# A change to a kernel

A Trainium2 kernel in raw Bass. Each change is traced through the code before it is run; then its result is given, and at the end why.

## The inputs

From the reference program:

~~~python
kernel_name = 'mk_decoder_preln_d1_seqx_r4_41ae4d'
~~~

The reference program's inputs, by name, type and shape:

~~~text
x: float32 [8, 512, 256]
ctx_1024: float32 [8, 64, 256]
mask_SxS2_ik1: int32 [512, 64]
L0_attn_w_q: float32 [16, 64, 256]
L0_attn_w_k: float32 [16, 64, 256]
L0_attn_w_v: float32 [16, 64, 256]
L0_attn_w_o: float32 [1024, 256]
L0_xattn_Wq: float32 [256, 256]
L0_xattn_bq: float32 [256]
L0_xattn_Wk: float32 [256, 256]
L0_xattn_bk: float32 [256]
L0_xattn_Wv: float32 [256, 256]
L0_xattn_bv: float32 [256]
L0_ffn_w1_w: float32 [1024, 256]
L0_ffn_w1_s: float32 [1024]
L0_ffn_w2_w: float32 [1024, 256]
L0_ffn_w2_s: float32 [1024]
L0_ffn_h1_w: float32 [1024, 1024]
L0_ffn_h1_s: float32 [1024]
L0_ffn_h2_w: float32 [1024, 1024]
L0_ffn_h2_s: float32 [1024]
L0_ffn_w3_w: float32 [256, 1024]
L0_ffn_w3_s: float32 [256]
~~~

## The kernel

This version passes the check below. Parts that the changes do not touch are left out, as marked.

~~~python
import concourse.bass as bass
from concourse import mybir
from contextlib import ExitStack
B, T, C, H = 8, 512, 256, 16
NT = 4
NEG = -1e30
EPS = 1e-5
NG, NP = B * H, B * H // 2
class Waits:
    def __init__(self, e):
        self.e, self.at = e, {}
    def wait_ge(self, sem, n):
# ... lines 13 to 36 stand in the diff
    o += [("consts",), ("ln", 0, 0), ("xload", 1), ("xk", 0), ("xk", 1), ("xt", 0, 0), ("xq", 0)]
    o += [("xv", w) for w in range(4)]
    j = 5
    for n, kind in ((0, "xs"), (2, "xe"), (2, "xpt"), (1, "xo"), (0, "ln"), (1, "xt"), (6, None)):
        for _ in range(n):
            o.append(("piece", j))
            j += 1
            if j == 9:
                o.append(("flag", 2))
        if kind in ("ln", "xt"):
            o.append((kind, 0, 1))
# ... lines 48 to 50 left out
    beside = {("w", 7): (("xt", 0),), ("h", 0): (("xq",),), ("h", 1): (("xs",), ("xe",)), ("h", 3): (("xpt",),),
# ... lines 52 to 95 left out
def program(nc, A, out):
    RMAX = bass.bass_isa.ReduceOp.max
    f32, f32r, i32 = mybir.dt.float32, mybir.dt.float32r, mybir.dt.int32
    ACT, ALU, AX = mybir.ActivationFunctionType, mybir.AluOpType, mybir.AxisListType
    root = ExitStack()
    x1_d = nc.dram_tensor("x1_scratch", (B, T, C), f32, kind="Internal").ap()
    x2_d = nc.dram_tensor("x2_scratch", (B, T, C), f32, kind="Internal").ap()
    h_d = nc.dram_tensor("h_scratch", (B, 8, 128, T), f32, kind="Internal").ap()
    x_in = A["x"].rearrange("b (t p) c -> b p t c", p=128)
    x1_v = x1_d.rearrange("b (t p) c -> b p t c", p=128)
    x2_v = x2_d.rearrange("b (t p) c -> b p t c", p=128)
    out_v = out.rearrange("b (t p) c -> b p t c", p=128)
    def sem(name):
        return root.enter_context(nc.semaphore(name))
    def sbf(cx, name, shape, dt=f32):
# ... lines 111 to 138 stand in the diff
    s1c = sbf(root, "s1c", [128, 4, 8])
    s3b = sbf(root, "s3b", [128, 256])
    hw = sbf(root, "hw", [128, 2, 8, 1024], f32r)
    rmax = [sbf(root, f"rmax{i}", [128, 16]) for i in range(2)]
    flag = [sbf(root, f"flag{i}", [128, 2]) for i in range(3)]
    XWq = sbf(root, "XWq", [128, 2, 2, 256], f32r)
    kT = sbf(root, "kT", [128, 2, 2, 512], f32r)
    vT = sbf(root, "vT", [128, 4, 2, 256], f32r)
    bqk = sbf(root, "bqk", [128, 2, 2])
    m01 = sbf(root, "m01", [128, 256])
    mneg = sbf(root, "mneg", [128, 256])
    xs = [sbf(root, f"xs{i}", [128, NT, 256]) for i in range(2)]
# ... lines 151 to 154 left out
    sf = sbf(root, "sf0", [128, 4, 64])
    pf = [sbf(root, f"pf{i}", [128, 4, 128]) for i in range(2)]
    pT = sbf(root, "pT0", [128, 2, 512], f32r)
    sm = sbf(root, "sm0", [128, NT, 9])
    st = sbf(root, "st0", [128, 12])
    gt = [sbf(root, f"gt{i}", [128, 512]) for i in range(2)]
    go = sbf(root, "go", [128, 1024])
    stg = sbf(root, "stg", [128, 1024])
    cx = ExitStack()
    XWk = sbf(cx, "XWk", [128, 2, 2, 256], f32r)
    XWv = sbf(cx, "XWv", [128, 2, 2, 256], f32r)
    ctr = sbf(cx, "ctr", [128, 2, 2, 512], f32r)
# ... lines 167 to 181 stand in the diff
    s_T, s_pthi, s_ptlo = sem("s_T"), sem("s_pthi"), sem("s_ptlo")
    s_av, s_ytmp, s_y = sem("s_av"), sem("s_ytmp"), sem("s_y")
    s_yhi, s_ylo = sem("s_yhi"), sem("s_ylo")
    s_o, s_xacc = sem("s_o"), sem("s_xacc")
    flat = lambda w, i: w[:, i, :, :].rearrange("p k f -> p (k f)")
    own = (slice(0, 64), slice(64, 128))
    OFF = {0: 0, 1: 512, 3: 896, 2: 1024}
# ... lines 189 to 203 stand in the diff
        kind = item[0]
        if kind == "xt":
            return s_xlo, 2 * item[1] + item[2] + 1
        if kind in "kq":
# ... lines 208 to 217 stand in the diff
            e.matmul(dst, whi, xlo, start=False, stop=False)
            return e.matmul(dst, wlo, xhi, start=False, stop=last)
        def beside(item):
            kind, bank = item[0], psum[Gbank[item]]
            if item in before:
                w.wait_ge(*side_done(before[item]))
            if kind == "xt":
                _, b, j = item
                w.wait_ge(s_const, 2)
                w.wait_ge(s_ln, 4 * b + 4)
                for t in range(NT):
                    m = e.transpose(bank[:, t * 128:t * 128 + 128], xn[:, t, j * 128:j * 128 + 128], ident[:, :])
                m.then_inc(s_xnT, 1)
            elif kind in "kq":
                P = item[1]
                b, fs = P // 8, slice(P % 8 * 128, P % 8 * 128 + 128)
                W, X = (Wk if kind == "k" else Wq), XTb[b % 2]
                w.wait_ge(s_alo, K_W if kind == "k" else Q_W)
                w.wait_ge(s_xlo, xT_done(b))
                for c in range(2):
                    m = mm3(bank[:, :], W[:, 0, c, fs], W[:, 1, c, fs], X[:, 0, c, :], X[:, 1, c, :], c == 0, c == 1)
                m.then_inc(s_qk, 1)
            elif kind == "v":
                _, Hf, t = item
                b, hh = divmod(Hf, 2)
                X, ts, fs = XTb[b % 2], slice(t * 128, t * 128 + 128), slice(hh * 512, hh * 512 + 512)
                w.wait_ge(s_alo, V_W)
                w.wait_ge(s_xlo, xT_done(b))
                for c in range(2):
# ... lines 247 to 252 stand in the diff
                w.wait_ge(s_ylo, 2 * Qr + 2)
                for t in (2 * tt, 2 * tt + 1):
                    o, ts = bank[:, t % 2 * 256:t % 2 * 256 + 256], slice(t * 128, t * 128 + 128)
                    for i in range(2):
                        P = 2 * Qr + i
# ... lines 258 to 332 stand in the diff
                _, b, j = item
# ... lines 334 to 347 stand in the diff
                w.wait_ge(s_av, 8 * (Hf - 1))
# ... lines 349 to 378 stand in the diff
        beside(("xt", 0, 1))
        beside(("k", 0))
        piece(2)
        piece(3)
        beside(("q", 0))
        piece(4)
        piece(5)
# ... lines 386 to 413 stand in the diff
        def piece(j):
# ... lines 415 to 428 stand in the diff
            w.wait_ge(s_ln, 4 * b + 1)
            for t in range(NT):
                m = e.bn_aggr(small[:, t, 6:8], small[:, t, 0:6])
            m.then_inc(s_ln, 1)
            w.wait_ge(s_ln, 4 * b + 2)
            e.tensor_scalar(small[:, :, 8:9], small[:, :, 7:8], EPS, None, ALU.add).then_inc(s_ln, 1)
        def ln_norm(b, t0):
# ... lines 436 to 442 stand in the diff
        def beside(item):
            kind, bank = item[0], psum[Gbank[item]]
            if kind == "xt":
                _, b, j = item
                w.wait_ge(s_xhi, 2 * b + j + 1)
# ... lines 448 to 495 stand in the diff
        ln_norm(0, 0)
        ln_norm(0, 2)
        piece(0)
        piece(1)
        beside(("xt", 0, 0))
        beside(("xt", 0, 1))
        beside(("k", 0))
        piece(2)
        piece(3)
        beside(("q", 0))
        piece(4)
        piece(5)
# ... lines 508 to 563 stand in the diff
            if P >= 4:
                w.wait_ge(s_o, 2 * ((P - 4) // 2) + 2)
# ... lines 566 to 577 stand in the diff
                        pattern=[[-1, 128]], channel_multiplier=1).then_inc(s_const, 1)
# ... lines 579 to 615 stand in the diff
    O2 = later_order()
    nth = {}
    for item in O2:
        nth[item] = len([i for i in nth if i[0] == item[0]])
    s_ld2 = [sem(f"s_ld2_{k}") for k in range(6)]
    s_hi2, s_lo2v, s_lo2p = sem("s_hi2"), sem("s_lo2v"), sem("s_lo2p")
    s_cld = [sem(f"s_cld{k}") for k in range(5)]
    s_m01, s_pz = sem("s_m01"), sem("s_pz")
    s_xs = [sem("s_xs0"), sem("s_xs1")]
    s_ln2, s_rstd2 = sem("s_ln2"), sem("s_rstd2")
# ... lines 626 to 679 left out
    for item in O2:
        if item[0] == "w":
            F += [("g", *item[1:]), ("u", *item[1:])]
        elif item[0] in ("h", "gh", "gout"):
            F.append(item)
        elif item[0] in ("xk", "xv", "xs", "xpt"):
            Xi.append(item)
        elif item[0] in ("xt", "xq", "xo"):
# ... lines 688 to 723 left out
    def pe_rest(e, w):
# ... lines 725 to 744 left out
        for item in O2:
# ... lines 746 to 839 left out
            elif kind == "gout":
                b, tt = a
# ... lines 842 to 856 left out
    def act_rest(e, w):
        def copy(dst, src):
            return e.activation(dst, src, ACT.Copy)
        for item in O2:
            kind, *a = item
            if kind == "piece":
                src, hi, lo, tile, k, _ = pieces[a[0]]
                w.wait_ge(s_ld2[k], ld_at[a[0]])
                copy(hi, tile).then_inc(s_hi2, 1)
            elif kind == "xk":
                w.wait_ge(s_xkf, a[0] + 1)
                copy(kT[:, 0, a[0], :], qf[a[0]][:, :]).then_inc(s_xkhi, 1)
            elif kind == "xv":
                w.wait_ge(s_xvf, a[0] + 1)
                copy(vT[:, a[0], 0, :], qf[a[0] % 2][:, 0:256]).then_inc(s_xvhi, 1)
            elif kind == "xt":
                b, which = a
                for j in range(2):
# ... lines 875 to 879 left out
                    copy(XTs[:, 0, j, :], bank2[(*item, j)][:, :]).then_inc(s_x2hi, 1)
            elif kind == "xq":
                b = a[0]
                for m in range(2):
                    w.wait_ge(s_xqf, 2 * b + m + 1)
                    w.wait_ge(s_xS, b)
                    copy(qT[:, 0, m, :], qf[m][:, :]).then_inc(s_xqhi, 1)
            elif kind == "xe":
# ... lines 888 to 892 left out
                for t in range(4):
                    i = e.activation(pf[b % 2][:, t, o:o + 64], sf[:, t, :], ACT.Exp, bias=st[:, t:t + 1], scale=1.0,
                                     accum_out=st[:, 4 + t:5 + t])
                i.then_inc(s_xe, 1)
            elif kind == "xpt":
# ... lines 898 to 900 left out
                copy(pT[:, 0, :], bank2[item][:, :]).then_inc(s_xphi, 1)
            elif kind == "w":
# ... lines 903 to 910 left out
                e.activation(gt[n % 2][:, :], bank2["g", b, m][:, :], ACT.Silu,
                             scale=s1c[:, 0, m:m + 1]).then_inc(s_silu, 1)
                if m not in POOL_HI:
# ... lines 914 to 920 left out
                    copy(Hb[:, 0, m, :], gt[n % 2][:, :]).then_inc(s_hhi[1], 1)
            elif kind == "h":
# ... lines 923 to 929 left out
                e.activation(go_[n % 2], bank2[item][:, :], ACT.Gelu, scale=s1c[:, 2, m:m + 1]).then_inc(s_gelu, 1)
            elif kind == "w3":
                w.wait_ge(s_wl3[a[0]], 16)
                w.wait_ge(s_xS, B)
                w.wait_ge(s_xo, 2 * B)
                copy(w3f[0][:, a[0] * 1024:a[0] * 1024 + 1024], stage3[a[0]]).then_inc(s_w3hi, 1)
            elif kind == "wsplit":
                m = a[0]
                w.wait_ge(s_wl3[m % 2], 16 * (m // 2 + 2))
                w.wait_ge(s_hid, 8 * (B - 1) + m + 1)
                copy(hw[:, 0, m, :], stage3[m % 2]).then_inc(s_w3hi, 1)
            elif kind == "gh":
# ... lines 942 to 945 left out
                if n < 2:
                    w.wait_ge(s_hlo, 8 * B)
                e.activation(gt[n % 2][:, :], bank2[item][:, :], ACT.Gelu,
                             scale=s1c[:, 3, m:m + 1]).then_inc(s_gelu2, 1)
# ... lines 950 to 952 left out
                else:
                    w.wait_ge(s_hid, 8 * B)
                copy(Hb[:, 0, m, :], gt[n % 2][:, :]).then_inc(s_ghi, 1)
    def dve_rest(e, w):
        def minus(dst, x, y):
            return e.tensor_tensor(dst, x, y.bitcast(f32), ALU.subtract)
# ... lines 959 to 964 left out
        for item in O2:
            kind, *a = item
            if kind == "piece":
                src, hi, lo, tile, k, on = pieces[a[0]]
                if on == "v":
                    w.wait_ge(s_hi2, a[0] + 1)
                    minus(lo, tile, hi).then_inc(s_lo2v, 1)
# ... lines 972 to 974 left out
            elif kind == "consts":
# ... lines 976 to 978 left out
                e.tensor_scalar(mneg[:, :], m01[:, :], 1.0, 1e9, ALU.subtract, ALU.mult).then_inc(s_m01, 1)
            elif kind == "ln":
                b, which = a
                at, x = ln_at(b, which), xs[0 if which or not b else 1]
# ... lines 983 to 991 left out
                w.wait_ge(s_ln2, at + 1)
# ... lines 993 to 995 left out
                w.wait_ge(s_ln2, at + 2)
                e.tensor_scalar(sm[:, :, 8:9], sm[:, :, 7:8], EPS, None, ALU.add).then_inc(s_ln2, 1)
# ... lines 998 to 1002 left out
            elif kind == "xk":
# ... lines 1004 to 1009 left out
                e.tensor_scalar(qf[m][:, :], bank2[item][:, :], bqk[:, 1, m:m + 1], None, ALU.add).then_inc(s_xkf, 1)
                w.wait_ge(s_xkhi, m + 1)
                minus(kT[:, 1, m, :], qf[m][:, :], kT[:, 0, m, :]).then_inc(s_xklo, 1)
            elif kind == "xv":
# ... lines 1014 to 1018 left out
                e.tensor_tensor(qf[i % 2][:, 0:256], bank2[item][:, 0:256], bvb, ALU.add).then_inc(s_xvf, 1)
                w.wait_ge(s_xvhi, i + 1)
                minus(vT[:, i, 1, :], qf[i % 2][:, 0:256], vT[:, i, 0, :]).then_inc(s_xvlo, 1)
            elif kind == "xt":
                b, which = a
                for j in range(2):
                    w.wait_ge(s_x2hi, xt_at(b, which) - 1 + j)
                    minus(XTs[:, 1, j, :], bank2[(*item, j)][:, :], XTs[:, 0, j, :]).then_inc(s_x2lo, 1)
            elif kind == "xq":
                b = a[0]
                for m in range(2):
# ... lines 1030 to 1035 left out
                    e.tensor_scalar(qf[m][:, :], bank2[(*item, m)][:, :], bqk[:, 0, m:m + 1], None,
                                    ALU.add).then_inc(s_xqf, 1)
            elif kind == "xs":
# ... lines 1039 to 1043 left out
                e.tensor_tensor(s4, bank2[item][:, 0:256], m01[:, :], ALU.mult).then_inc(s_xmask, 1)
                w.wait_ge(s_xmask, 3 * b + 1)
                e.tensor_tensor(s4, s4, mneg[:, :], ALU.add).then_inc(s_xmask, 1)
                w.wait_ge(s_xmask, 3 * b + 2)
                w.wait_ge(s_xn, 4 * b)
                e.tensor_reduce(st[:, 0:4], sf[:, :, :], AX.X, ALU.max, negate=True).then_inc(s_xmask, 1)
            elif kind == "xe":
                w.wait_ge(s_xe, a[0] + 1)
                e.reciprocal(st[:, 8:12], st[:, 4:8]).then_inc(s_xr, 1)
            elif kind == "xpt":
                w.wait_ge(s_xphi, a[0] + 1)
                minus(pT[:, 1, :], bank2[item][:, :], pT[:, 0, :]).then_inc(s_xplo, 1)
            elif kind == "xo":
                b = a[0]
                w.wait_ge(s_xs[0], 16 * (b + 2))
                for tt in range(2):
                    xv = xs[0][:, 2 * tt:2 * tt + 2, :].rearrange("p t c -> p (t c)")
                    w.wait_ge(s_xo, 2 * b + tt + 1)
                    e.tensor_tensor(xv, xv, bank2[(*item, tt)][:, :], ALU.add).then_inc(s_xacc2, 1)
            elif kind == "w":
# ... lines 1064 to 1069 left out
                e.scalar_tensor_tensor(g[:, :], bank2["u", b, m][:, :], s1c[:, 1, m:m + 1], g[:, :], ALU.mult,
                                       ALU.mult).then_inc(s_h, 1)
                w.wait_ge(*hhi_at(b, m))
                minus(Hb[:, 1, m, :], g[:, :], Hb[:, 0, m, :]).then_inc(s_hlo, 1)
            elif kind == "flag":
                i = 1 if a[0] == 1 else 0
                w.wait_ge(s_rest, seen[2])
                e.tensor_reduce(flag[a[0]][:, 0:1], rmax[i][:, 0:seen[i]], AX.X, ALU.max).then_inc(s_rest, 1)
# ... lines 1078 to 1084 left out
            elif kind == "w3":
                cs = slice(a[0] * 1024, a[0] * 1024 + 1024)
                w.wait_ge(s_w3hi, a[0] + 1)
                minus(w3f[1][:, cs], stage3[a[0]], w3f[0][:, cs]).then_inc(s_w3lo, 1)
            elif kind == "wsplit":
                m = a[0]
                w.wait_ge(s_w3hi, m + 3)
                minus(hw[:, 1, m, :], stage3[m % 2], hw[:, 0, m, :]).then_inc(s_w3lo, 1)
            elif kind == "gsplit":
                b, m = a
                w.wait_ge(s_h2hi, 8 * b + m + 1)
                minus(Gb[1][:, m, :], hl[m % 4], Gb[0][:, m, :]).then_inc(s_h2lo, 1)
            elif kind == "gh":
# ... lines 1098 to 1100 left out
                minus(Hb[:, 1, m, :], gt[n % 2][:, :], Hb[:, 0, m, :]).then_inc(s_glo, 1)
            elif kind == "gout":
                b, tt = a
# ... lines 1104 to 1107 left out
                w.wait_ge(s_final[tt], 16 * b)
                if b == 0:
                    w.wait_ge(s_x2T, 4 * B)
                e.tensor_tensor(o[:, 0:256], bank[:, 0:256], s3b[:, :], ALU.mult)
                e.tensor_tensor(o[:, 256:512], bank[:, 256:512], s3b[:, :], ALU.mult).then_inc(s_fs, 1)
# ... lines 1113 to 1115 left out
                e.tensor_tensor(o, o, xv, ALU.add).then_inc(s_fs, 1)
    def pool_rest(e, w):
# ... lines 1118 to 1121 left out
        for item in O2:
            kind, *a = item
            if kind == "piece":
                src, hi, lo, tile, k, on = pieces[a[0]]
                if on == "p":
                    w.wait_ge(s_hi2, a[0] + 1)
                    e.tensor_tensor(lo, tile, hi.bitcast(f32), ALU.subtract).then_inc(s_lo2p, 1)
# ... lines 1129 to 1134 left out
            elif kind == "xq":
                b = a[0]
                for m in range(2):
                    w.wait_ge(s_xqhi, 2 * b + m + 1)
                    e.tensor_tensor(qT[:, 1, m, :], qf[m][:, :], qT[:, 0, m, :].bitcast(f32),
                                    ALU.subtract).then_inc(s_xqlo, 1)
            elif kind == "xe":
# ... lines 1142 to 1144 left out
                for t in range(4):
                    p = pf[b % 2][:, t, o:o + 64]
                    e.tensor_scalar(p, p, st[:, 8 + t:9 + t], 1.0, ALU.mult, ALU.mult).then_inc(s_xn, 1)
# ... lines 1148 to 1153 left out
            elif kind == "w":
                b, m = a
                n = 8 * b + m
                if m in POOL_HI:
# ... lines 1158 to 1164 left out
                    e.tensor_scalar(Hb[:, 0, m, :], gt[n % 2][:, :], 1.0, 1.0, ALU.mult,
                                    ALU.mult).then_inc(s_hhi[0], 1)
            elif kind == "gsplit":
# ... lines 1168 to 1171 left out
                else:
                    w.wait_ge(s_gu, 16 * B)
                e.tensor_scalar(Gb[0][:, m, :], hl[m % 4], 1.0, 1.0, ALU.mult, ALU.mult).then_inc(s_h2hi, 1)
    def sp_rest(e, w):
        for item in O2:
            kind, *a = item
            if kind == "xload":
# ... lines 1179 to 1182 left out
                w.wait_ge(s_x1st[b % 2], 16 * (b // 2 + 1))
                e.dma_start(xs[i][:, :, :], x1_v[b]).then_inc(s_xs[i], 16)
            elif kind == "piece":
                src, hi, lo, tile, k, _ = pieces[a[0]]
# ... lines 1187 to 1195 left out
            elif kind == "xpt":
# ... lines 1197 to 1202 left out
                e.dma_start(xs[0][:, :, :], x1_v[b]).then_inc(s_xs[0], 16)
# ... lines 1204 to 1218 left out
            elif kind == "w3":
# ... lines 1220 to 1222 left out
                else:
                    w.wait_ge(s_ln2, ln_at(B - 1, 1) + 4)
                    w.wait_ge(s_x2st, 16 * B)
# ... lines 1226 to 1230 left out
            elif kind == "gfetch":
                b, m = a
                n = 8 * b + m
                if n < 4:
                    w.wait_ge(s_xqlo, 2 * B)
                    w.wait_ge(s_xpT, B)
# ... lines 1237 to 1247 left out
            elif kind == "gout":
                b, tt = a
# ... lines 1250 to 1332 left out
~~~

## The check

Each version is built for the chip and then run in the instruction-level simulator with its race detector on. The run must end, and the outputs must be finite and agree with the reference within bounds. A version can fail by a data race, a semaphore race, a deadlock, NaN or inf, wrong values, a read of memory that it has not written, or a refusal by the build. The simulator fills memory that was never written with NaN and refuses most reads of bytes that still belong to an earlier tile.

## Change 1, to the kernel above

~~~diff
--- before.py
+++ after.py
@@ -13,24 +13,25 @@
         if n > self.at.get(sem.name, 0):
             self.at[sem.name] = n
             self.e.wait_ge(sem, n)
-def side_work(g, pos):
-    P, a = divmod(g, 2)
-    b, p = divmod(P, 8)
+def beside_pair(p):
+    b, q = divmod(p, 8)
     out = []
-    if a == 0 and p == 4 and b + 1 < B:
-        out.append(("xt", b + 1, pos))
-    if a == 0 and P + 1 < NP:
-        out.append(("qk"[1 - pos], P + 1))
-    if g == 0:
-        out.append(("v", 0, 1 + pos))
-    if g == 1 and pos == 0:
-        out.append(("v", 0, 3))
-    if a == 1 and pos == 0 and P // 4 + 1 < 2 * B:
-        out.append(("v", P // 4 + 1, p % 4))
-    if pos == 1 and g % 4 == 2 and g >= 6:
-        out.append(("o", (g - 6) // 4, 0))
-    if pos == 1 and g % 4 == 3 and g >= 6:
-        out.append(("o", (g - 7) // 4, 1))
+    if p + 1 < NP:
+        out.append(("k", p + 1))
+    if 2 <= p < NP + 2:
+        out.append(("av", 2 * (p - 2) + 1))
+    if p + 1 < NP:
+        out.append(("q", p + 1))
+    if p == 0:
+        out += [("v", 0, t) for t in (1, 2, 3)]
+    if p >= 1 and (p + 3) // 4 < 2 * B:
+        out.append(("v", (p + 3) // 4, (p + 3) % 4))
+    if 1 <= p < NP + 1:
+        out.append(("av", 2 * (p - 1)))
+    if b + 1 < B and q in (2, 3):
+        out.append(("xt", b + 1, q - 2))
+    if p >= 3:
+        out.append(("o", (p - 3) // 2, (p - 3) % 2))
     return out
 def later_order():
     o = [("xload", 0)] + [("piece", j) for j in range(5)]
@@ -111,28 +112,26 @@
         return cx.enter_context(nc.sbuf_tensor(name, shape, dt))
     psum = [root.enter_context(nc.psum_tensor(f"bank{i}", [128, 512], f32)) for i in range(8)]
     ident = sbf(root, "ident", [128, 128])
-    identr = sbf(root, "identr", [128, 128], f32r)
     half = sbf(root, "half", [128, NT])
     cx = ExitStack()
-    cmask = sbf(cx, "cmask", [128, 128])
-    cmaskr = sbf(cx, "cmaskr", [128, 128], f32r)
+    cmask = sbf(cx, "cmask", [128, 512])
     Wq = sbf(cx, "Wq", [128, 2, 2, 1024], f32r)
     Wk = sbf(cx, "Wk", [128, 2, 2, 1024], f32r)
     Wv = sbf(cx, "Wv", [128, 2, 2, 1024], f32r)
     Wo = sbf(cx, "Wo", [128, 2, 8, 256], f32r)
     XTb = [sbf(cx, f"XT{i}", [128, 2, 2, 512], f32r) for i in range(2)]
-    Kb = [sbf(cx, f"K{i}", [128, 2, 2, 512], f32r) for i in range(2)]
+    Kb = [sbf(cx, f"K{i}", [128, 2, 512], f32r) for i in range(2)]
     Qb = [sbf(cx, f"Q{i}", [128, 2, 512], f32r) for i in range(2)]
     Vb = [sbf(cx, f"V{i}", [128, NT, 4, 256], f32r) for i in range(2)]
-    Pb = [sbf(cx, f"P{i}", [128, 1280]) for i in range(2)]
+    Pb = [sbf(cx, f"P{i}", [128, 2, 1280]) for i in range(2)]
     PTb = [sbf(cx, f"PT{i}", [128, 2, 1280], f32r) for i in range(2)]
     Yb = [sbf(cx, f"Y{i}", [128, 2, 512], f32r) for i in range(4)]
     Yf = sbf(cx, "Yf0", [128, 512])
     ytmp = sbf(cx, "ytmp", [128, 512])
-    xb = [sbf(cx, f"x{i}", [128, NT, 256]) for i in range(2)]
+    xb = [sbf(cx, f"x{i}", [128, NT, 256]) for i in range(3)]
     xn = sbf(cx, "xn", [128, NT, 256])
     small = sbf(cx, "lnsmall", [128, NT, 9])
-    stats = [sbf(cx, f"stats{i}", [128, 12]) for i in range(4)]
+    stats = [sbf(cx, f"stats{i}", [128, 24]) for i in range(4)]
     cx.close()
     w1 = sbf(root, "w1", [128, 2, 2, 1024], f32r)
     w2 = sbf(root, "w2", [128, 2, 2, 1024], f32r)
@@ -167,15 +166,14 @@
     more = [sbf(cx, f"stage{i}", [128, 1024]) for i in range(4)]
     cx.close()
     Hb = sbf(root, "Hb", [128, 2, 8, 512], f32r)
-    s_const, s_identr = sem("s_const"), sem("s_identr")
-    s_xld = [sem("s_xld0"), sem("s_xld1")]
+    s_const = sem("s_const")
+    s_xld = [sem(f"s_xld{k}") for k in range(3)]
     s_x1st = [sem("s_x1st0"), sem("s_x1st1")]
-    s_ald = [sem(f"s_ald{k}") for k in range(3)]
+    s_ald = [sem(f"s_ald{k}") for k in range(4)]
     s_ahi, s_alo = sem("s_ahi"), sem("s_alo")
     s_ln, s_rstd = sem("s_ln"), sem("s_rstd")
     s_xnT, s_xhi, s_xlo = sem("s_xnT"), sem("s_xhi"), sem("s_xlo")
     s_qk, s_qkhi, s_qklo = sem("s_qk"), sem("s_qkhi"), sem("s_qklo")
-    s_kswap = [sem("s_kswap0"), sem("s_kswap1")]
     s_v, s_vhi, s_vlo = sem("s_v"), sem("s_vhi"), sem("s_vlo")
     s_S, s_max, s_exp = sem("s_S"), sem("s_max"), sem("s_exp")
     s_recip, s_norm = sem("s_recip"), sem("s_norm")
@@ -189,15 +187,14 @@
     POFF = {3: 0, 2: 512, 1: 896, 0: 1152}
     GROUPS = [[2], [1, 3], [0]]
     apieces = []
-    atiles = [Pb[0][:, 0:1024], Pb[1][:, 0:1024], xb[1][:, :, :].rearrange("p t c -> p (t c)")]
+    atiles = [Pb[i // 2][:, i % 2, 0:1024] for i in range(4)]
     for name, W, scale in (("wk", Wk, 1.0), ("wq", Wq, 0.125), ("wv", Wv, 1.0), ("wo", Wo, 1.0)):
         for c in range(2):
             cs = slice(c * 1024, c * 1024 + 1024)
             apieces.append((A[name][:, cs], flat(W, 0)[:, cs], flat(W, 1)[:, cs], scale))
     K_W, Q_W, V_W, O_W = 2, 4, 6, 8
     first = [("xt", 0, 0), ("xt", 0, 1), ("k", 0), ("q", 0), ("v", 0, 0)]
-    side = first + [i for g in range(NG + 2) for pos in (0, 1) for i in side_work(g, pos)]
-    side += [("o", 31, 0), ("o", 31, 1)][len([i for i in side if i[0] == "o" and i[1] == 31]):]
+    side = first + [i for p in range(NP + 3) for i in beside_pair(p)]
     Gbank = {item: 6 + n % 2 for n, item in enumerate(side)}
     before = {item: side[n - 2] for n, item in enumerate(side) if n >= 2}
     def side_done(item):
@@ -208,10 +205,19 @@
             return s_qklo, 2 * item[1] + 1 + (kind == "q")
         if kind == "v":
             return s_vlo, 4 * item[1] + item[2] + 1
+        if kind == "av":
+            return s_y, item[1] + 1
         return s_xacc, 2 * item[1] + item[2] + 1
     def xT_done(b):
         return 2 * b + 2
-    SD = {3: 1, 2: 2, 1: 3, 0: 4}
+    def at_S(P, i):
+        return 4 * P + 4 - i
+    def at_exp(P, i, a):
+        return 8 * P + 2 * (3 - i) + a + 1
+    def at_norm(P, i, a):
+        return 8 * P + (2 * a + 4 - i if i >= 2 else 4 + 2 * a + 2 - i)
+    def Sbank(P, i, a):
+        return psum[2 * ((3 - i) % 2) + a]
     def pe_attention(e, w):
         def mm3(dst, whi, wlo, xhi, xlo, first, last):
             e.matmul(dst, whi, xhi, start=first, stop=False)
@@ -247,6 +253,20 @@
                     m = mm3(bank[:, :], X[:, 0, c, ts], X[:, 1, c, ts], Wv[:, 0, c, fs], Wv[:, 1, c, fs],
                             c == 0, c == 1)
                 m.then_inc(s_v, 1)
+            elif kind == "av":
+                g = item[1]
+                P, a = divmod(g, 2)
+                Hf = P // 4
+                V, PT = Vb[Hf % 2], PTb[g % 2]
+                w.wait_ge(s_vlo, 4 * Hf + 4)
+                w.wait_ge(s_ptlo, 3 * g + 3)
+                n = 0
+                for j in range(4):
+                    for part in range(2):
+                        n += 1
+                        m = e.matmul(bank[:, 128 * j:512], V[:, j, P % 4, a * 128:a * 128 + 128],
+                                     PT[:, part, OFF[j]:OFF[j] + 512 - 128 * j], start=n == 1, stop=n == 8)
+                m.then_inc(s_av, 1)
             else:
                 _, Qr, tt = item
                 w.wait_ge(s_alo, O_W)
@@ -258,75 +278,69 @@
                         Y = Yb[P % 4]
                         m = mm3(o, Y[:, 0, ts], Y[:, 1, ts], Wo[:, 0, P % 8, :], Wo[:, 1, P % 8, :], i == 0, i == 1)
                 m.then_inc(s_o, 1)
-        def scores(g, i):
-            P, a = divmod(g, 2)
-            k = 4 * g + 3 - i
-            bank, n, qs = psum[k % 3], 128 * (i + 1), slice(i * 128, i * 128 + 128)
+        def scores(P, i):
+            n, qs = 128 * (i + 1), slice(i * 128, i * 128 + 128)
             Q, K = Qb[P % 2], Kb[P % 2]
             w.wait_ge(s_qklo, 2 * P + 2)
-            w.wait_ge(s_kswap[P % 2], 32 * (P // 2 + 1))
-            w.wait_ge(s_exp, k - 2)
-            for o in range(2):
-                e.matmul(bank[:, 0:n], Q[:, a, qs], K[:, o, a, 0:n], start=o == 0, stop=False)
-            w.wait_ge(s_identr, 2)
-            e.matmul(bank[:, n - 128:n], identr[:, :], cmaskr[:, :], start=False, stop=True).then_inc(s_S, 1)
+            w.wait_ge(s_max, 2 * at_S(P, i) - 4)
+            for k, (x, y) in enumerate(((0, 0), (0, 1), (1, 0))):
+                for a in range(2):
+                    m = e.matmul(Sbank(P, i, a)[:, 0:n], Q[own[a], x, qs], K[own[a], y, 0:n], start=k == 0,
+                                 stop=k == 2)
+            m.then_inc(s_S, 1)
         def transposes(g, u):
             k = 3 * g + u
-            bank, Pt, at = psum[3 + k % 2], Pb[g % 2], 0
+            bank, Pt, at = psum[4 + k % 2], Pb[g // 2 % 2][:, g % 2, :], 0
             w.wait_ge(s_ptlo, k - 1)
             for j in GROUPS[u]:
                 for i in range(j, 4):
-                    w.wait_ge(s_norm, 4 * g + SD[i])
+                    w.wait_ge(s_norm, at_norm(g // 2, i, g % 2))
                     m = e.transpose(bank[:, at:at + 128], Pt[:, POFF[i] + j * 128:POFF[i] + j * 128 + 128],
                                     ident[:, :])
                     at += 128
             m.then_inc(s_T, 1)
-        def av(g):
-            P, a = divmod(g, 2)
-            Hf = P // 4
-            bank, V, PT = psum[5], Vb[Hf % 2], PTb[g % 2]
-            w.wait_ge(s_vlo, 4 * Hf + 4)
-            w.wait_ge(s_y, g)
-            w.wait_ge(s_ptlo, 3 * g + 3)
-            n = 0
-            for j in range(4):
-                for part in range(2):
-                    n += 1
-                    m = e.matmul(bank[:, 128 * j:512], V[:, j, P % 4, a * 128:a * 128 + 128],
-                                 PT[:, part, OFF[j]:OFF[j] + 512 - 128 * j], start=n == 1, stop=n == 8)
-            m.then_inc(s_av, 1)
         for item in first:
             beside(item)
-        for g in range(NG + 2):
-            cur, prev = g < NG, 1 <= g <= NG
-            if prev:
-                transposes(g - 1, 0)
-            if cur:
-                scores(g, 3)
-            if g >= 2:
-                av(g - 2)
-            if cur:
-                scores(g, 2)
-                scores(g, 1)
-            if prev:
-                transposes(g - 1, 1)
-            for item in side_work(g, 0):
+        for p in range(NP + 3):
+            cur, prev = p < NP, 1 <= p <= NP
+            todo = {i: [s for s in beside_pair(p) if s[0] == i] for i in ("k", "av", "q", "v", "xt", "o")}
+            late = [s for s in todo["av"] if s[1] % 2]
+            early = [s for s in todo["av"] if s[1] % 2 == 0]
+            if cur:
+                scores(p, 3)
+            if prev:
+                transposes(2 * p - 2, 0)
+            for item in todo["k"] + late:
                 beside(item)
             if cur:
-                scores(g, 0)
-            if prev:
-                transposes(g - 1, 2)
-            for item in side_work(g, 1):
+                scores(p, 2)
+            if prev:
+                transposes(2 * p - 2, 1)
+            for item in todo["q"]:
                 beside(item)
-        for item in [i for i in side[-2:] if i[:2] == ("o", 31) and i not in side_work(NG, 1) + side_work(NG + 1, 1)]:
-            beside(item)
+            if prev:
+                transposes(2 * p - 2, 2)
+            if cur:
+                scores(p, 1)
+            for item in todo["v"] + early:
+                beside(item)
+            if prev:
+                transposes(2 * p - 1, 0)
+            if cur:
+                scores(p, 0)
+            if prev:
+                transposes(2 * p - 1, 1)
+            for item in todo["xt"] + todo["o"]:
+                beside(item)
+            if prev:
+                transposes(2 * p - 1, 2)
     def act_attention(e, w):
         def copy(dst, src, scale=1.0):
             return e.activation(dst, src, ACT.Copy, scale=scale)
         def piece(j):
             src, hi, lo, scale = apieces[j]
-            w.wait_ge(s_ald[j % 3], 16 * (j // 3 + 1))
-            copy(hi, atiles[j % 3], scale).then_inc(s_ahi, 1)
+            w.wait_ge(s_ald[j % 4], 16 * (j // 4 + 1))
+            copy(hi, atiles[j % 4], scale).then_inc(s_ahi, 1)
         def beside(item):
             kind, bank = item[0], psum[Gbank[item]]
             if kind == "xt":
@@ -334,14 +348,13 @@
                 w.wait_ge(s_xnT, 2 * b + j + 1)
                 if b >= 2:
                     w.wait_ge(s_qk, 16 * (b - 1))
+                    w.wait_ge(s_v, 8 * (b - 1))
                 copy(XTb[b % 2][:, 0, j, :], bank[:, :]).then_inc(s_xhi, 1)
             elif kind in "kq":
                 P = item[1]
                 w.wait_ge(s_qk, 2 * P + 1 + (kind == "q"))
-                w.wait_ge(s_S, 8 * (P - 1))
-                T1 = Kb[P % 2][:, 0] if kind == "k" else Qb[P % 2][:, :, :]
-                copy(T1[own[0], 0, :], bank[own[0], :])
-                copy(T1[own[1], 1, :], bank[own[1], :]).then_inc(s_qkhi, 1)
+                w.wait_ge(s_S, 4 * (P - 1))
+                copy((Kb if kind == "k" else Qb)[P % 2][:, 0, :], bank[:, :]).then_inc(s_qkhi, 1)
             elif kind == "v":
                 _, Hf, t = item
                 w.wait_ge(s_v, 4 * Hf + t + 1)
@@ -349,30 +362,25 @@
                 v4 = Vb[Hf % 2][:, t, :, :].rearrange("p q (s d) -> p q s d", d=64)
                 src = bank[:, :].rearrange("p (q a d) -> p q a d", q=4, a=2)
                 copy(v4[:, :, 0:4:3, :], src).then_inc(s_vhi, 1)
-        def exp(g, i):
-            k = 4 * g + 3 - i
-            n, Pt, st_ = 128 * (i + 1), Pb[g % 2], stats[g % 4]
-            w.wait_ge(s_max, k + 1)
-            w.wait_ge(s_T, 3 * (g - 1))
-            if g < 2:
-                w.wait_ge(s_alo, 7 + g)
-            e.activation(Pt[:, POFF[i]:POFF[i] + n], psum[k % 3][:, 0:n], ACT.Exp, bias=st_[:, i:i + 1], scale=1.0,
-                         accum_out=st_[:, 4 + i:5 + i]).then_inc(s_exp, 1)
+            elif kind == "av":
+                g = item[1]
+                main, other = own[g % 2], own[1 - g % 2]
+                w.wait_ge(s_av, g + 1)
+                w.wait_ge(s_y, g)
+                copy(ytmp[main, :], bank[other, :]).then_inc(s_ytmp, 1)
+        def exp(P, i, a):
+            n, st_ = 128 * (i + 1), stats[P % 4]
+            k = 2 * (3 - i) + a
+            p = Pb[P % 2][:, a, POFF[i]:POFF[i] + n]
+            w.wait_ge(s_max, at_exp(P, i, a))
+            e.activation(p, p, ACT.Exp, bias=st_[:, k:k + 1], scale=-1.0,
+                         accum_out=st_[:, 8 + k:9 + k]).then_inc(s_exp, 1)
         def pt_high(g, u):
             k = 3 * g + u
             at, base = 128 * sum(4 - j for j in GROUPS[u]), OFF[GROUPS[u][0]]
             w.wait_ge(s_T, k + 1)
             w.wait_ge(s_av, g - 1)
-            copy(PTb[g % 2][:, 0, base:base + at], psum[3 + k % 2][:, 0:at]).then_inc(s_pthi, 1)
-        def y_other(g):
-            main, other = (own[0], own[1]) if g % 2 == 0 else (own[1], own[0])
-            w.wait_ge(s_av, g + 1)
-            w.wait_ge(s_y, g)
-            copy(ytmp[main, :], psum[5][other, :]).then_inc(s_ytmp, 1)
-        w.wait_ge(s_const, 2)
-        copy(identr[:, :], ident[:, :]).then_inc(s_identr, 1)
-        w.wait_ge(s_const, 5)
-        copy(cmaskr[:, :], cmask[:, :]).then_inc(s_identr, 1)
+            copy(PTb[g % 2][:, 0, base:base + at], psum[4 + k % 2][:, 0:at]).then_inc(s_pthi, 1)
         piece(0)
         piece(1)
         beside(("xt", 0, 0))
@@ -386,28 +394,46 @@
         beside(("v", 0, 0))
         piece(6)
         piece(7)
-        for g in range(NG + 2):
-            cur, prev = g < NG, 1 <= g <= NG
-            if prev:
-                pt_high(g - 1, 0)
-            if g >= 2:
-                y_other(g - 2)
-            if cur:
-                exp(g, 3)
-            if prev:
-                pt_high(g - 1, 1)
-            if cur:
-                exp(g, 2)
-            for item in side_work(g, 0):
+        for p in range(NP + 3):
+            cur, prev = p < NP, 1 <= p <= NP
+            todo = {i: [s for s in beside_pair(p) if s[0] == i] for i in ("k", "av", "q", "v", "xt")}
+            late = [s for s in todo["av"] if s[1] % 2]
+            early = [s for s in todo["av"] if s[1] % 2 == 0]
+            if prev:
+                pt_high(2 * p - 2, 0)
+            if cur:
+                exp(p, 3, 0)
+            for item in todo["k"]:
                 beside(item)
             if cur:
-                exp(g, 1)
-            if prev:
-                pt_high(g - 1, 2)
-            for item in side_work(g, 1):
+                exp(p, 3, 1)
+            for item in late:
                 beside(item)
-            if cur:
-                exp(g, 0)
+            if prev:
+                pt_high(2 * p - 2, 1)
+            if cur:
+                exp(p, 2, 0)
+                exp(p, 2, 1)
+            for item in todo["q"]:
+                beside(item)
+            if prev:
+                pt_high(2 * p - 2, 2)
+            if cur:
+                exp(p, 1, 0)
+                exp(p, 1, 1)
+            for item in todo["v"] + early:
+                beside(item)
+            if prev:
+                pt_high(2 * p - 1, 0)
+            if cur:
+                exp(p, 0, 0)
+                exp(p, 0, 1)
+            if prev:
+                pt_high(2 * p - 1, 1)
+            for item in todo["xt"]:
+                beside(item)
+            if prev:
+                pt_high(2 * p - 1, 2)
     def dve_attention(e, w):
         def minus(dst, a, b):
             return e.tensor_tensor(dst, a, b.bitcast(f32), ALU.subtract)
@@ -415,14 +441,14 @@
             src, hi, lo, scale = apieces[j]
             w.wait_ge(s_ahi, j + 1)
             if scale != 1.0:
-                m = e.scalar_tensor_tensor(lo, atiles[j % 3], scale, hi.bitcast(f32), ALU.mult, ALU.subtract)
+                m = e.scalar_tensor_tensor(lo, atiles[j % 4], scale, hi.bitcast(f32), ALU.mult, ALU.subtract)
             else:
-                m = minus(lo, atiles[j % 3], hi)
+                m = minus(lo, atiles[j % 4], hi)
             m.then_inc(s_alo, 1)
         def ln_sums(b, t0):
-            w.wait_ge(s_xld[b % 2], 16 * (b // 2 + 1))
+            w.wait_ge(s_xld[b % 3], 16 * (b // 3 + 1))
             for t in range(t0, t0 + 2):
-                m = e.bn_stats(small[:, t, 0:6], xb[b % 2][:, t, :])
+                m = e.bn_stats(small[:, t, 0:6], xb[b % 3][:, t, :])
             if t0:
                 m.then_inc(s_ln, 1)
         def ln_scale(b):
@@ -436,7 +462,7 @@
             w.wait_ge(s_rstd, b + 1)
             w.wait_ge(s_xnT, 2 * b)
             for t in range(t0, t0 + 2):
-                m = e.tensor_scalar(xn[:, t, :], xb[b % 2][:, t, :], small[:, t, 6:7], small[:, t, 8:9],
+                m = e.tensor_scalar(xn[:, t, :], xb[b % 3][:, t, :], small[:, t, 6:7], small[:, t, 8:9],
                                     ALU.subtract, ALU.mult)
             if t0:
                 m.then_inc(s_ln, 1)
@@ -448,48 +474,50 @@
                 minus(XTb[b % 2][:, 1, j, :], bank[:, :], XTb[b % 2][:, 0, j, :]).then_inc(s_xlo, 1)
             elif kind in "kq":
                 P = item[1]
+                T1 = (Kb if kind == "k" else Qb)[P % 2]
                 w.wait_ge(s_qkhi, 2 * P + 1 + (kind == "q"))
-                if kind == "k" and P >= 2:
-                    w.wait_ge(s_kswap[P % 2], 32 * (P // 2))
-                T1 = Kb[P % 2][:, 0] if kind == "k" else Qb[P % 2][:, :, :]
-                minus(T1[own[1], 0, :], bank[own[0], :], T1[own[0], 0, :])
-                minus(T1[own[0], 1, :], bank[own[1], :], T1[own[1], 1, :]).then_inc(s_qklo, 1)
+                minus(T1[:, 1, :], bank[:, :], T1[:, 0, :]).then_inc(s_qklo, 1)
             elif kind == "v":
                 _, Hf, t = item
                 w.wait_ge(s_vhi, 4 * Hf + t + 1)
                 v4 = Vb[Hf % 2][:, t, :, :].rearrange("p q (s d) -> p q s d", d=64)
                 src = bank[:, :].rearrange("p (q a d) -> p q a d", q=4, a=2)
                 minus(v4[:, :, 1:3, :], src, v4[:, :, 0:4:3, :]).then_inc(s_vlo, 1)
+            elif kind == "av":
+                g = item[1]
+                main = own[g % 2]
+                w.wait_ge(s_ytmp, g + 1)
+                w.wait_ge(s_ylo, g // 2)
+                e.tensor_tensor(Yf[main, :], bank[main, :], ytmp[main, :], ALU.add).then_inc(s_y, 1)
             else:
                 _, Qr, tt = item
                 b = Qr // 4
-                xt = xb[b % 2][:, 2 * tt:2 * tt + 2, :].rearrange("p t c -> p (t c)")
+                xt = xb[b % 3][:, 2 * tt:2 * tt + 2, :].rearrange("p t c -> p (t c)")
                 w.wait_ge(s_o, 2 * Qr + tt + 1)
                 w.wait_ge(s_ln, 4 * b + 4)
                 if Qr % 4:
                     w.wait_ge(s_xacc, 2 * Qr + tt - 1)
                 e.tensor_tensor(xt, xt, bank[:, :], ALU.add).then_inc(s_xacc, 1)
-        def row_max(g, i):
-            k = 4 * g + 3 - i
-            w.wait_ge(s_S, k + 1)
-            w.wait_ge(s_norm, 4 * (g - 3))
-            e.tensor_reduce(stats[g % 4][:, i:i + 1], psum[k % 3][:, 0:128 * (i + 1)], AX.X, ALU.max,
-                            negate=True).then_inc(s_max, 1)
-        def recip(g, i0):
-            st_ = stats[g % 4]
-            w.wait_ge(s_exp, 4 * g + SD[i0])
-            e.reciprocal(st_[:, 8 + i0:10 + i0], st_[:, 4 + i0:6 + i0]).then_inc(s_recip, 1)
+        def row_max(P, i, a):
+            n, k = 128 * (i + 1), 2 * (3 - i) + a
+            w.wait_ge(s_S, at_S(P, i))
+            w.wait_ge(s_norm, 8 * (P - 3))
+            w.wait_ge(s_T, 6 * (P - 1))
+            w.wait_ge(s_const, 5)
+            if P < 2:
+                w.wait_ge(s_alo, 2 * P + a + 5)
+            e.tensor_tensor_reduce(Pb[P % 2][:, a, POFF[i]:POFF[i] + n], Sbank(P, i, a)[:, 0:n], cmask[:, 512 - n:512],
+                                   -1.0, 3.0e38, ALU.add, ALU.min, stats[P % 4][:, k:k + 1]).then_inc(s_max, 1)
+        def recip(P, i0):
+            st_, k = stats[P % 4], 0 if i0 == 2 else 4
+            w.wait_ge(s_exp, at_exp(P, i0, 1))
+            e.reciprocal(st_[:, 16 + k:20 + k], st_[:, 8 + k:12 + k]).then_inc(s_recip, 1)
         def pt_low(g, u):
             k = 3 * g + u
             at, base = 128 * sum(4 - j for j in GROUPS[u]), OFF[GROUPS[u][0]]
             PT = PTb[g % 2]
             w.wait_ge(s_pthi, k + 1)
-            minus(PT[:, 1, base:base + at], psum[3 + k % 2][:, 0:at], PT[:, 0, base:base + at]).then_inc(s_ptlo, 1)
-        def y_sum(g):
-            main = own[g % 2]
-            w.wait_ge(s_ytmp, g + 1)
-            w.wait_ge(s_ylo, g // 2)
-            e.tensor_tensor(Yf[main, :], psum[5][main, :], ytmp[main, :], ALU.add).then_inc(s_y, 1)
+            minus(PT[:, 1, base:base + at], psum[4 + k % 2][:, 0:at], PT[:, 0, base:base + at]).then_inc(s_ptlo, 1)
         ln_sums(0, 0)
         ln_sums(0, 2)
         ln_scale(0)
@@ -508,56 +536,72 @@
         beside(("v", 0, 0))
         piece(6)
         piece(7)
-        for g in range(NG + 2):
-            cur, prev = g < NG, 1 <= g <= NG
-            b, h = divmod(g, H)
+        for p in range(NP + 3):
+            cur, prev = p < NP, 1 <= p <= NP
+            b, q = divmod(p, 8)
             ahead = b + 1 < B
-            if prev:
-                recip(g - 1, 0)
-                pt_low(g - 1, 0)
-            if ahead and h == 8:
+            todo = {i: [s for s in beside_pair(p) if s[0] == i] for i in ("k", "av", "q", "v", "xt", "o")}
+            late = [s for s in todo["av"] if s[1] % 2]
+            early = [s for s in todo["av"] if s[1] % 2 == 0]
+            if cur:
+                row_max(p, 3, 0)
+            if prev:
+                pt_low(2 * p - 2, 0)
+            if cur:
+                row_max(p, 3, 1)
+            for item in todo["k"] + late:
+                beside(item)
+            if cur:
+                row_max(p, 2, 0)
+                row_max(p, 2, 1)
+            if prev:
+                pt_low(2 * p - 2, 1)
+            for item in todo["q"]:
+                beside(item)
+            if cur:
+                recip(p, 2)
+            if prev:
+                pt_low(2 * p - 2, 2)
+            if cur:
+                row_max(p, 1, 0)
+                row_max(p, 1, 1)
+            if ahead and q == 1:
+                ln_sums(b + 1, 0)
+                ln_sums(b + 1, 2)
+            for item in todo["v"] + early:
+                beside(item)
+            if ahead and q == 1:
+                ln_scale(b + 1)
+            if prev:
+                pt_low(2 * p - 1, 0)
+            if cur:
+                row_max(p, 0, 0)
+                row_max(p, 0, 1)
+            if ahead and q == 2:
+                ln_norm(b + 1, 0)
                 ln_norm(b + 1, 2)
-            if cur:
-                row_max(g, 3)
-            if g >= 2:
-                y_sum(g - 2)
-            if cur:
-                row_max(g, 2)
-                row_max(g, 1)
-            if prev:
-                pt_low(g - 1, 1)
-            if cur:
-                recip(g, 2)
-            for item in side_work(g, 0):
+            if prev:
+                pt_low(2 * p - 1, 1)
+            if cur:
+                recip(p, 0)
+            for item in todo["xt"] + todo["o"]:
                 beside(item)
-            if ahead and h == 6:
-                ln_sums(b + 1, 0)
-            if ahead and h == 7:
-                ln_scale(b + 1)
-            if cur:
-                row_max(g, 0)
-            if prev:
-                pt_low(g - 1, 2)
-            for item in side_work(g, 1):
-                beside(item)
-            if ahead and h == 6:
-                ln_sums(b + 1, 2)
-            if ahead and h == 7:
-                ln_norm(b + 1, 0)
-        for item in [i for i in side[-2:] if i[:2] == ("o", 31) and i not in side_work(NG, 1) + side_work(NG + 1, 1)]:
-            beside(item)
+            if prev:
+                pt_low(2 * p - 1, 2)
     def pool_attention(e, w):
         def rstd(b):
             w.wait_ge(s_ln, 4 * b + 3)
             w.wait_ge(s_const, 3)
             e.tensor_tensor(small[:, :, 8:9], small[:, :, 8:9], half[:, :].rearrange("p (t o) -> p t o", o=1),
                             ALU.pow).then_inc(s_rstd, 1)
-        def normalise(g, i0):
-            Pt, st_ = Pb[g % 2], stats[g % 4]
-            w.wait_ge(s_recip, 2 * g + 1 + (i0 == 0))
-            for i in (i0 + 1, i0):
-                p = Pt[:, POFF[i]:POFF[i] + 128 * (i + 1)]
-                e.tensor_scalar(p, p, st_[:, 8 + i:9 + i], 1.0, ALU.mult, ALU.mult).then_inc(s_norm, 1)
+        def normalise(P, i0):
+            st_ = stats[P % 4]
+            w.wait_ge(s_recip, 2 * P + 1 + (i0 == 0))
+            for a in range(2):
+                for i in (i0 + 1, i0):
+                    k = 16 + 2 * (3 - i) + a
+                    p = Pb[P % 2][:, a, POFF[i]:POFF[i] + 128 * (i + 1)]
+                    e.tensor_scalar(p, p, st_[:, k:k + 1], 1.0, ALU.mult, ALU.mult).then_inc(s_norm, 1)
         def y_split(P):
             Y = Yb[P % 4]
             w.wait_ge(s_y, 2 * P + 2)
@@ -566,12 +610,6 @@
             e.tensor_scalar(Y[:, 0, :], Yf[:, :], 1.0, 1.0, ALU.mult, ALU.mult).then_inc(s_yhi, 1)
             w.wait_ge(s_yhi, P + 1)
             e.tensor_tensor(Y[:, 1, :], Yf[:, :], Y[:, 0, :].bitcast(f32), ALU.subtract).then_inc(s_ylo, 1)
-        def swap(P):
-            K = Kb[P % 2]
-            w.wait_ge(s_qklo, 2 * P + 1)
-            w.wait_ge(s_S, 8 * (P - 1))
-            for a in range(2):
-                e.dma_start(K[own[1 - a], 1], K[own[a], 0]).then_inc(s_kswap[P % 2], 16)
         e.memset(ident[:, :], 0.0).then_inc(s_const, 1)
         w.wait_ge(s_const, 1)
         e.affine_select(out=ident[:, :], in_=ident[:, :], compare_op=ALU.not_equal, fill=1.0, base=0,
@@ -579,37 +617,34 @@
         e.memset(half[:, :], -0.5).then_inc(s_const, 1)
         e.memset(cmask[:, :], 0.0).then_inc(s_const, 1)
         w.wait_ge(s_const, 4)
-        e.affine_select(out=cmask[:, :], in_=cmask[:, :], compare_op=ALU.is_ge, fill=NEG, base=0,
+        e.affine_select(out=cmask[:, 384:512], in_=cmask[:, 384:512], compare_op=ALU.is_ge, fill=NEG, base=0,
                         pattern=[[-1, 128]], channel_multiplier=1).then_inc(s_const, 1)
         rstd(0)
-        swap(0)
-        for g in range(NG + 2):
-            b, h = divmod(g, H)
-            if 1 <= g <= NG:
-                normalise(g - 1, 0)
-            if g >= 2 and g % 2 == 1:
-                y_split((g - 2) // 2)
-            if g < NG:
-                normalise(g, 2)
-            if b + 1 < B and h == 7:
+        for p in range(NP + 3):
+            b, q = divmod(p, 8)
+            if 1 <= p <= NP:
+                normalise(p - 1, 0)
+            if 2 <= p < NP + 2:
+                y_split(p - 2)
+            if p < NP:
+                normalise(p, 2)
+            if b + 1 < B and q == 1:
                 rstd(b + 1)
-            if g % 2 == 0 and g // 2 + 1 < NP:
-                swap(g // 2 + 1)
     def sp_attention(e, w):
         def piece(j):
-            w.wait_ge(s_alo, j - 2)
-            e.dma_start(atiles[j % 3], apieces[j][0]).then_inc(s_ald[j % 3], 16)
+            w.wait_ge(s_alo, j - 3)
+            e.dma_start(atiles[j % 4], apieces[j][0]).then_inc(s_ald[j % 4], 16)
         e.dma_start(xb[0][:, :, :], x_in[0]).then_inc(s_xld[0], 16)
         for j in range(8):
             piece(j)
-        w.wait_ge(s_alo, 6)
-        e.dma_start(xb[1][:, :, :], x_in[1]).then_inc(s_xld[1], 16)
+        for b in (1, 2):
+            e.dma_start(xb[b][:, :, :], x_in[b]).then_inc(s_xld[b], 16)
         for b in range(B):
             w.wait_ge(s_xacc, 8 * b + 8)
-            e.dma_start(x1_v[b], xb[b % 2][:, :, :]).then_inc(s_x1st[b % 2], 16)
-            if b + 2 < B:
+            e.dma_start(x1_v[b], xb[b % 3][:, :, :]).then_inc(s_x1st[b % 2], 16)
+            if b + 3 < B:
                 w.wait_ge(s_x1st[b % 2], 16 * (b // 2 + 1))
-                e.dma_start(xb[b % 2][:, :, :], x_in[b + 2]).then_inc(s_xld[b % 2], 16)
+                e.dma_start(xb[b % 3][:, :, :], x_in[b + 3]).then_inc(s_xld[b % 3], 16)
     def attention_over(w):
         w.wait_ge(s_xacc, 8 * B)
         w.wait_ge(s_x1st[(B - 1) % 2], 16 * ((B + 1) // 2))
~~~

### Trace

1. Hunks in order.
- `side_work` becomes `beside_pair(p)`, ordered k, odd av, q, v, even av, xt, o.
- Buffers: identr and cmaskr go, cmask is 512 wide, K loses its swapped copy, Pb doubles, xb becomes 3, stats 24 wide.
- Semaphores: s_identr and s_kswap go, s_xld has 3, s_ald 4.
- `atiles` are four slices of Pb. New counts: `at_S`, `at_exp`, `at_norm`. Scores use banks 0-3, transposes 4-5, side items and av 6-7.
- PE scores use 64-row operands per head. The mask moves to DVE's `tensor_tensor_reduce`. exp runs in place in SBUF with scale -1.
- ACT, DVE, Pool and SP loops run per pair; swap DMAs go; x is triple-buffered.

2. Space, in bytes per partition: ident 512, half 16, cmask 2048, four weights 65536, XT 16384, K 8192, Q 8192, V 32768, P 20480, PT 20480, Y 16384, Yf and ytmp 4096, xb 12288, xn 4096, small 144, stats 384. Total 212000, against about 208 KiB. It fits by about 800; padding half and small to 32 costs 32 more. Other reservations are not printed. The root loses identr's 512, so the later phase gains room.

3. Side order. PE runs k+late, q, v+early, xt+o, exactly the list order that gives `Gbank` and `before`. DVE uses the same order. At p=0: k1, q1, v(0,1..3). At p=5: k6, av7, q6, v(2,0), av8, o(1,0). Last: av126 at p=64, av127 at p=65, o(31,0) at 65, o(31,1) at 66. Each item appears once, and the s_y, s_vlo and s_xacc targets rise in that order.

4. Score banks. Score n=`at_S(P,i)` uses pair (3-i)%2. Reuse needs both row_max of score n-2, i.e. 2n-4, which is the printed wait. For P=0, i=1: n=3, wait 2. For P=63, i=0: n=256, wait 508. The increment sits on the last matmul (a=1). Does it cover a=0? The Trainium skill's TensorE page says MATMULs complete in program order, so it does. Row tiles 0 and 64 write banks 0 and 1 (or 2 and 3), never one bank. Each bank has its own start and stop.

5. Operands. `Q[own[a], x, qs]` and `K[own[a], y, 0:n]` both start at partition 64a, so contraction is over head a alone. Terms hi·hi, hi·lo and lo·hi give the three-product sum. The swapped K copy has no printed reader left.

6. Mask and max. With arguments scale -1, seed 3.0e38, add, min, the output is -(S+mask) and the accumulator is min = -max. exp(-1·out + bias) = exp(S-max). Masked entries give exp(-1e30), zero. cmask's last 128 columns hold the diagonal; `512-n:512` puts them under the last block. The Trainium skill does not say how this builder orders those arguments; names and use fit together. Only one input is in PSUM. All start at partition 0.

7. Does row_max overwrite P too soon? `w.wait_ge(s_T, 6 * (P - 1))` covers both heads of P-2: g=2P-3 ends at 6(P-1). Stats: normalise(P-4) ends at 8(P-3), the printed wait. The staging alias: tile 2P+a is last used by piece 4+2P+a, s_alo 5+2P+a, also printed. Piece j waits j-3, which is the completion of piece j-4.

8. Norm counts. Pool emits, for P, a=0 i=3,2, then a=1 i=3,2 (1..4), then a=0 i=1,0, then a=1 i=1,0 (5..8). `at_norm(P,2,1)`=8P+4 and `at_norm(P,1,0)`=8P+5 match. recip reads 8:12 to 16:20 after exp 8P+4, and 12:16 to 20:24 after 8P+8. normalise's column 16+2(3-i)+a matches.

9. Transposes and PT. k=3g+u waits s_ptlo k-1, the end of k-2 in that bank. pt_high waits s_av g-1, av(g-2). At iteration p, pt_high(2p-1,0) needs av(2p-3), the late item already issued. No cycle there.

10. Y chain. av(2p-2) on DVE needs s_ylo p-1, i.e. y_split(p-2) on Pool. That one needs s_y 2p-2, the late av of the same p, earlier on every queue, and normalise(p-1,0), whose recip is in DVE iteration p-1. `s_o` for P=p-2 asks for an o issued by p-2. o at p=3 needs s_ylo 4? Correction: Qr=0 asks for 2, from y_split(1) at p=3; p=5 asks for 4 from y_split(3). Both arrive.

11. K/Q reuse: ACT waits s_S 4(P-1), all scores of P-2. V reuse: v(2,0) at p=5 needs s_av 8, and av7 is issued just before. XT reuse: the new `s_v >= 8*(b-1)` plus s_qk covers both readers. v(2,0) at p=5 needs batch 1's XT, filled at p=2,3 after ln_norm in p=2. ln_norm precedes xt on DVE, and rstd is issued in Pool iteration 1.

12. Queue order, middle trip: scores(p,1) needs row_max(p,3,1), which DVE reaches after pt_low(2p-2,0); PE issued that transpose earlier. scores(p,0) needs row_max(p,2,1); q needs k done. v+early on DVE follows row_max(p,1,1), whose scores precede them on PE. Nothing points backwards.

13. Removed waits. s_identr protected only the PE mask; cmask is now covered by `s_const >= 5` on DVE. s_kswap goes with its DMAs. y_other's s_av and s_y waits reappear in the av branch.

14. x stores. With b+3<B false from b=5, stores 5 and 7 may both be in flight on s_x1st[1]. Could a wait for 48 be met by a mixture? `attention_over` waits 64, needing all increments, and later 48 waits would follow it. Which queues call it is not printed, but buffers of the later phase reuse the attention phase's addresses, so that order is needed regardless. Loads reuse xb[b%3] only after the store's wait, and s_xacc proves the earlier load landed.

15. Weighing: no fault follows from the printed lines. The riskiest new access is row_max writing Pb, which serves as staging and as the transposes' source; `s_alo` and `s_T` in row_max close it. Residual risks are the margin of about 800 bytes, the `tensor_tensor_reduce` argument meaning and the shared store semaphore. The forecast is a pass.

Verdict before the run: it passes the check (chance of passing: 79 in 100).

### Result

The version passed the check. It also gave the right result on a Trainium2 chip.

## Why change 1 passed

A near version deadlocked:

~~~text
DeadlockException: Deadlock detected!
simulate(): machine quiescent with 54 timeline(s) still parked — deadlock:
  core 0 I-10416: parked on SemWait { wait: SyncWait { sync_type: semaphore, id: 122, ant_name: Some("s_vlo"), wait_mode: sem_ge_imm, wait_value: Some(9), wait_reg: None }, receive_overhead_ns: 29 }
  core 0 I-2062: parked on SemWait { wait: SyncWait { sync_type: semaphore, id: 131, ant_name: Some("s_av"), wait_mode: sem_ge_imm, wait_value: Some(8), wait_reg: None }, receive_overhead_ns: 8 }
~~~

From that version to this one:

~~~diff
--- before.py
+++ after.py
@@ -25,6 +25,6 @@
     if p == 0:
         out += [("v", 0, t) for t in (1, 2, 3)]
-    if p // 4 + 1 < 2 * B and p < NP:
-        out.append(("v", p // 4 + 1, p % 4))
+    if p >= 1 and (p + 3) // 4 < 2 * B:
+        out.append(("v", (p + 3) // 4, (p + 3) % 4))
     if 1 <= p < NP + 1:
         out.append(("av", 2 * (p - 1)))
~~~

The tightest place is V-buffer reuse. `v(2,0)` writes `Vb[0]`, which av 0 to 7 read, so its copy waits `w.wait_ge(s_av, 8 * (Hf - 1))` = 8. Av 7 comes from `("av", 2 * (p - 2) + 1)` at p=5. The new condition, `(p + 3) // 4`, also puts `v(2,0)` at p=5, after the late av. The pattern repeats: `v(3,0)` at p=9 needs 16, and av 15 precedes it there. The fill is still early enough: `v(2,3)` comes at p=8 and av 16 at p=9.

The near version used `p // 4 + 1`, which puts `v(2,0)` at p=4. Its side order there is k5, av5, q5, v(2,0), av6, o(0,1). The message shows a wait for `s_av` 8, likely ACT's copy for `v(2,0)`. It also shows a wait for `s_vlo` 9 = 4·2+0+1, which is `side_done` of `v(2,0)`; likely PE stands there before o(0,1), the next user of that bank. After av 6, `s_av` is 7. Av 7 stands behind that PE wait, so neither moves.

The rule comes from the code: an in-order queue must issue the awaited producer before it blocks on an item that depends on that producer. The message confirms it.

The trace in hindsight. Step 11 decided it: "v(2,0) at p=5 needs s_av 8, and av7 is issued just before"; q6 lies between them, and the near run hangs on this count. Step 3 supplies the order.

Step 1 has one false detail that does not touch the verdict: it says that the SP loop runs per pair, but the printed `sp_attention` still runs `for b in range(B)`, once per batch. 

Recounted: 212000 bytes with about 800 spare; score waits 2 and 508; norm counts 8P+4 and 8P+5; staging 2P+a+5; final store wait 64.

Step 2 left reservations open, and the build settles the space. Step 6 guessed the `tensor_tensor_reduce` argument order; the correct results in the simulator and on the chip support it. Step 14 rested on left-out lines: the calls of `attention_over` and the order of later 48 waits are not printed, though the pass shows that the checker found no semaphore race there.

To carry over. When work is rescheduled over shared in-order queues with double-buffered tiles, take the first refill of each buffer and check that its last reader, and what that reader waits for, are each issued earlier on their own queue than any wait there that depends on the refill or on that reader. Then check that the refill still ends before its first reader.
